# A change to a kernel

A Trainium2 kernel in raw Bass. Each change is traced through the code before it is run; then its result is given, and at the end why.

## The inputs

From the reference program:

~~~python
kernel_name = 'mk_adaln_ffn_d2_seqx_r8_b6a31a'
~~~

The reference program's inputs, by name, type and shape:

~~~text
x: float32 [8, 128, 128]
cond_1024: float32 [8, 128]
L0_cond_Wx: float32 [128, 128]
L0_cond_Wh: float32 [128, 128]
L0_cond_b: float32 [128]
L0_ffn_Wg: float32 [16, 128]
L0_ffn_W1: float32 [16, 128, 128]
L0_ffn_b1: float32 [16, 128]
L0_ffn_W2: float32 [16, 128, 128]
L0_ffn_b2: float32 [16, 128]
L0_ffn_W3: float32 [16, 128, 128]
L0_ffn_b3: float32 [16, 128]
L1_cond_weight: float32 [128, 128]
L1_ffn_W1: float32 [512, 128]
L1_ffn_b1: float32 [512]
L1_ffn_W2: float32 [128, 512]
L1_ffn_b2: float32 [128]
~~~

## The kernel

This version passes the check below. Parts that the changes do not touch are left out, as marked.

~~~python
from contextlib import ExitStack
import concourse.bass as bass
from concourse import mybir
ALU = mybir.AluOpType
ACT = mybir.ActivationFunctionType
AX_X = mybir.AxisListType.X
F32 = mybir.dt.float32
F32R = mybir.dt.float32r
BF16 = mybir.dt.bfloat16
P = 128
BATCH = 8
STEPS = 128
TOKENS = BATCH * STEPS
TILES = TOKENS // P
STEPS_PER_TILE = P // BATCH
BANK = 512
EXPERTS = 16
GROUPS = 4
TOP_GROUPS = 2
TOP_EXPERTS = 4
ROUTE_SCALE = 2.5
QB = 127.0
HIDDEN = 512
HB = HIDDEN // P
# ... lines 25 to 70 stand in the diff
        if kind == "W":
            return n // EXPERTS in ready_weights
# ... lines 73 to 84 stand in the diff
            if first + n - 1 == i:
# ... lines 86 to 124 stand in the diff
def bank_of(kind, i):
    if kind in ("SCORES", "WT", "Q"):
        return M
    if kind in ("X", "HP"):
        return R1 if i == TILES - 1 else R0
    return R1 if i == TILES - 1 else M
def bank_uses():
    count, place = [0, 0, 0], {}
    for kind, i in SCHEDULE:
        if kind in ("SCORES", "WT", "X", "Q", "HP", "T2", "OUT"):
            b = bank_of(kind, i)
# ... lines 136 to 139 left out
def adaln_ffn(nc, x_nat, xT, h0T, Wx, Wh, bh, WgT, W1T, W3T, W2T, b1T, b3T, b2e,
              condT, Wc, F1T, F2T, fb1, fb2, we_dram, out):
    with ExitStack() as ctx:
        def sb(name, shape, dt=F32):
            return ctx.enter_context(nc.sbuf_tensor(name, shape, dt))
        def psum(name):
            return ctx.enter_context(nc.psum_tensor(name, [P, BANK], F32))
        def sem(name):
            return ctx.enter_context(nc.semaphore(name))
        xT_sb = sb("xT_sb", [P, TOKENS])
        xn_sb = None
        h0_sb = sb("h0_sb", [P, BATCH])
        wx_sb, wh_sb = sb("wx_sb", [P, P]), sb("wh_sb", [P, P])
        bh_sb = sb("bh_sb", [1, P])
        ones_row = sb("ones_row", [1, BANK])
        hs = sb("hs", [P, TOKENS])
        hs_hi, hs_lo = sb("hs_hi", [P, TOKENS], F32R), sb("hs_lo", [P, TOKENS], F32R)
        w1_sb, w3_sb = sb("w1_sb", [P, EXPERTS * P]), sb("w3_sb", [P, EXPERTS * P])
        w2_sb = sb("w2_sb", [P, EXPERTS * P])
        w1_hi, w1_lo = sb("w1_hi", [P, EXPERTS * P], F32R), sb("w1_lo", [P, EXPERTS * P], F32R)
        w3_hi, w3_lo = sb("w3_hi", [P, EXPERTS * P], F32R), sb("w3_lo", [P, EXPERTS * P], F32R)
        b1_sb, b1_half, b3_sb = sb("b1_sb", [P, EXPERTS]), sb("b1_half", [P, EXPERTS]), sb("b3_sb", [P, EXPERTS])
        b2e_sb = sb("b2e_sb", [EXPERTS, P])
        wg_sb = sb("wg_sb", [P, EXPERTS])
        gate_t = sb("gate_t", [P, 4, 256])
        hid = sb("hid", [P, H_RING, 256])
        we_bc = sb("we_bc", [P, 2, EXPERTS, 256])
# ... lines 167 to 182 stand in the diff
        wc_sb, wc2 = sb("wc_sb", [P, P]), sb("wc2", [P, P])
        neg_half, d_sum, dT = sb("neg_half", [P, BATCH]), sb("d_sum", [P, BATCH]), sb("dT", [P, BATCH])
        dT_rep = sb("dT_rep", [P, P])
# ... lines 186 to 221 stand in the diff
        def wait_filled(eng, kind, i):
            b, n = USES[(kind, i)]
            eng.wait_ge(filled[b], n + 1)
        def wait_free(eng, kind, i):
            b, n = USES[(kind, i)]
            if n:
                eng.wait_ge(freed[b], n)
        def wait_read(eng, kind, i):
            b, n = USES[(kind, i)]
            eng.wait_ge(freed[b], n + 1)
        def tile_cols(i):
            return slice(i * P, (i + 1) * P)
        def chunk_cols(c):
            first, n = CHUNKS[c]
            return slice(first * P, (first + n) * P)
        def expert_cols(e):
            return slice(e * P, (e + 1) * P)
# ... lines 239 to 248 stand in the diff
            sp.dma_start(f2_sb[:], F2T).then_inc(l1_in, 16)
            sp.dma_start(w2_sb[:], W2T).then_inc(gate_in, 16)
            for kind, n in SCHEDULE:
                if kind == "WB":
                    first, k = CHUNKS[n]
                    cols = chunk_cols(n)
                    wait_read(sp, "WT", first + k - 1)
                    sp.dma_start(we_dram[:, cols], weT[:, cols]).then_inc(we_stored, 16)
                    sp.wait_ge(we_stored, 16 * (n + 1))
                    if n >= 2:
                        sp.wait_ge(hid_weighted, EXPERTS * (n - 1))
                    for q in range(4):
                        sp.dma_start(we_bc[:, n % 2, 4 * q:4 * q + 4, 0:k * P],
                                     we_dram[4 * q:4 * q + 4, cols].rearrange("(o e) t -> o e t", o=1)
                                     .broadcast_to([P, 4, k * P])).then_inc(we_loaded[n % 2], 16)
                if kind == "OUT":
                    wait_read(sp, "OUT", n)
                    sp.dma_start(out[n], out_sb[:, n, :]).then_inc(stored, 16)
            sp.wait_ge(stored, 16 * TILES)
        @block.gpsimd
        def _(pool):
            pool.memset(ones_row[:], 1.0).then_inc(ones_ready, 1)
            pool.memset(ident[:], 0.0).then_inc(ident_zero, 1)
            pool.wait_ge(ident_zero, 1)
            pool.affine_select(out=ident[:], in_=ident[:], compare_op=ALU.not_equal, fill=1.0,
                               base=0, pattern=[[-1, P]], channel_multiplier=1).then_inc(ident_ready, 1)
# ... lines 275 to 283 stand in the diff
                                       ALU.pow).then_inc(exp_ready, 1)
                if kind == "A":
                    w = chunk_of(n)[1] * P
                    pool.wait_ge(tanh_ready, n + 1)
                    pool.tensor_scalar(gate_t[:, n % 4, 0:w], gate_t[:, n % 4, 0:w], 1.0, 0.5,
                                       ALU.add, ALU.mult).then_inc(sig_ready, 1)
                if kind == "W":
                    c, e = divmod(n, EXPERTS)
                    w = chunk_of(n)[1] * P
                    pool.wait_ge(hid_ready, n + 1)
                    pool.wait_ge(we_loaded[c % 2], 64 * (c // 2 + 1))
                    pool.tensor_tensor(hid[:, n % H_RING, 0:w], hid[:, n % H_RING, 0:w],
                                       we_bc[:, c % 2, e, 0:w], ALU.mult).then_inc(hid_weighted, 1)
        @block.scalar
        def _(act):
            act.dma_start(bh_sb[:], bh).then_inc(xw_in, 16)
            act.dma_start(h0_sb[:], h0T).then_inc(rnn_in, 16)
            act.dma_start(b1_sb[:], b1T).then_inc(bias_in, 16)
            act.dma_start(b3_sb[:], b3T).then_inc(bias_in, 16)
            act.dma_start(wg_sb[:], WgT).then_inc(gate_in, 16)
            act.dma_start(b2e_sb[:], b2e).then_inc(gate_in, 16)
            act.dma_start(cond_sb[:], condT).then_inc(l1_in, 16)
            act.dma_start(wc_sb[:], Wc).then_inc(l1_in, 16)
            act.dma_start(fb1_bc[:], fb1.broadcast_to([P, HIDDEN])).then_inc(l1_in, 16)
            act.dma_start(fb2_bc[:], fb2.broadcast_to([P, P])).then_inc(l1_in, 16)
            for kind, n in SCHEDULE:
                if kind == "RNN":
                    cols = slice(n * BATCH, (n + 1) * BATCH)
                    bank, at = divmod(n * BATCH, BANK)
                    act.wait_ge(z_ready, n + 1)
                    act.activation(hs[:, cols], rnn_ps[bank][:, at:at + BATCH], ACT.Tanh).then_inc(h_ready, 1)
                if kind == "A":
                    e = n % EXPERTS
                    w = chunk_of(n)[1] * P
                    if n == 0:
                        act.wait_ge(b1_halved, 1)
# ... lines 320 to 325 stand in the diff
        @block.vector
        def _(dve):
            links = [0]
            def link(ins):
                links[0] += 1
                ins.then_inc(chain, 1)
                dve.wait_ge(chain, links[0])
            dve.memset(zeros16[:], 0.0)
            dve.memset(gmax[:], -1.0)
# ... lines 335 to 390 stand in the diff
                if kind == "SPLIT":
                    cols = chunk_cols(n)
                    dve.wait_ge(h_ready, (CHUNKS[n][0] + CHUNKS[n][1]) * STEPS_PER_TILE)
# ... lines 394 to 413 stand in the diff
                if kind == "B":
                    e = n % EXPERTS
                    w = chunk_of(n)[1] * P
                    h = hid[:, n % H_RING, 0:w]
                    if n >= H_RING:
                        dve.wait_ge(y_done, n - H_RING + 1)
                    dve.wait_ge(sig_ready, n + 1)
                    dve.scalar_tensor_tensor(out=h, in0=a_ps[n % 2][:, 0:w], scalar=b1_sb[:, e:e + 1],
                                             in1=gate_t[:, n % 4, 0:w], op0=ALU.add, op1=ALU.mult).then_inc(p_done, 1)
                    dve.wait_ge(p_done, n + 1)
                    dve.wait_ge(b_ready, n + 1)
                    dve.scalar_tensor_tensor(out=h, in0=b_ps[n % 2][:, 0:w], scalar=b3_sb[:, e:e + 1],
                                             in1=h, op0=ALU.add, op1=ALU.mult).then_inc(hid_ready, 1)
                if kind == "FIN":
# ... lines 428 to 434 stand in the diff
                    dve.tensor_tensor(zT[:, cols].rearrange("p (t b) -> p t b", b=BATCH),
                                      x1T[:, cols].rearrange("p (t b) -> p t b", b=BATCH),
                                      ysT[:].rearrange("p (o b) -> p o b", o=1).broadcast_to([P, w // BATCH, BATCH]),
# ... lines 438 to 474 stand in the diff
                    dve.scalar_tensor_tensor(out=out_sb[:, n, :], in0=banks[b][:, 0:P], scalar=deq[:, 2 * n + 1:2 * n + 2],
                                             in1=x1b[:, n, :], op0=ALU.mult, op1=ALU.add).then_inc(freed[b], 1)
# ... lines 477 to 497 stand in the diff
                w = CHUNKS[c][1] * P
                if CHUNKS[c][1] == 1:
                    return pe.matmul(ps[:, 0:w], w32[:, ex], hs[:, cols], start=True, stop=True)
                pe.matmul(ps[:, 0:w], lo[:, ex], hs_hi[:, cols], start=True, stop=False)
                pe.matmul(ps[:, 0:w], hi[:, ex], hs_lo[:, cols], start=False, stop=False)
                return pe.matmul(ps[:, 0:w], hi[:, ex], hs_hi[:, cols], start=False, stop=True)
            for kind, n in SCHEDULE:
# ... lines 505 to 532 stand in the diff
                    c = n // EXPERTS
                    if n == 0:
# ... lines 535 to 541 stand in the diff
                    products(a_ps[n % 2], w1_sb, w1_hi, w1_lo, n).then_inc(a_ready, 1)
                if kind == "B":
                    if n >= 2:
                        pe.wait_ge(hid_ready, n - 1)
                    products(b_ps[n % 2], w3_sb, w3_hi, w3_lo, n).then_inc(b_ready, 1)
# ... lines 547 to 552 stand in the diff
                    pe.matmul(y_ps[:, 0:w], w2_sb[:, expert_cols(e)], hid[:, n % H_RING, 0:w],
                              start=(e == 0), stop=False).then_inc(y_done, 1)
                if kind == "FIN":
                    wait_read(pe, "WT", CHUNKS[n][0] + CHUNKS[n][1] - 1)
                    pe.matmul(y_ps[:, 0:CHUNKS[n][1] * P], b2e_sb[:], weT[:, chunk_cols(n)],
                              start=False, stop=True).then_inc(chunk_y, 1)
                if kind == "X":
                    bank = banks[bank_of(kind, n)]
                    c = next(k for k, (first, m) in enumerate(CHUNKS) if first <= n < first + m)
                    pe.wait_ge(x1_ready, c + 1)
                    wait_free(pe, kind, n)
                    pe.transpose(bank[:, 0:P], x1T[:, tile_cols(n)], ident[:])
                    pe.matmul(bank[:, P:2 * P], zT[:, tile_cols(n)], wc_sb[:], start=True, stop=True,
                              skip_group_check=True).then_inc(filled[bank_of(kind, n)], 1)
                if kind == "Q":
                    pe.wait_ge(q_ready, n + 1)
                    wait_free(pe, kind, n)
                    pe.transpose(m_ps[:, 0:P // 2].bitcast(BF16), q_bf[:, n % 2, :], ident_bf[:]).then_inc(filled[M], 1)
                if kind == "HP":
                    b = bank_of(kind, n)
                    wait_read(pe, "Q", n)
                    wait_free(pe, kind, n)
                    pe.matmul(banks[b][:], qT[:, n % 2, :], f1_q[:], start=True, stop=True).then_inc(filled[b], 1)
                if kind == "T2":
                    b = bank_of(kind, n)
                    pe.wait_ge(q2_ready, n + 1)
                    wait_free(pe, kind, n)
                    for k in range(HB):
                        last = pe.transpose(banks[b][:, k * P // 2:(k + 1) * P // 2].bitcast(BF16),
                                            q2_bf[:, n % 2, k * P:(k + 1) * P], ident_bf[:])
                    last.then_inc(filled[b], 1)
                if kind == "OUT":
                    b = bank_of(kind, n)
                    wait_read(pe, "T2", n)
                    wait_free(pe, kind, n)
                    for k in range(HB):
                        last = pe.matmul(banks[b][:, 0:P], q2T[:, n % 2, k * P:(k + 1) * P], f2_q[:, k, :],
# ... lines 590 to 631 left out
~~~

## The check

Each version is built for the chip and then run in the instruction-level simulator with its race detector on. The run must end, and the outputs must be finite and agree with the reference within bounds. A version can fail by a data race, a semaphore race, a deadlock, NaN or inf, wrong values, a read of memory that it has not written, or a refusal by the build. The simulator fills memory that was never written with NaN and refuses most reads of bytes that still belong to an earlier tile.

## Change 1, to the kernel above

~~~diff
--- before.py
+++ after.py
@@ -25,46 +25,55 @@
 MAGIC = 1.5 * 2.0 ** 23
 E_CONST = 2.718281828459045
 CHUNKS = [(0, 1), (1, 1), (2, 2), (4, 2), (6, 2)]
+LAST_CHUNK = len(CHUNKS) - 1
 JOBS = len(CHUNKS) * EXPERTS
 H_RING = 24
-W_LAG = 13
+W_LAG = 14
 Y_LAG = W_LAG + 2
 QUOTA = 0.43
-GATE_STEPS = 14
+GATE_STAGES = 21
+GATE_WAIT = 9
+GATE_TAIL_US = 5.0
+SETUP_STAGES = 10
+SETUP_STEP = 20
+GATE_PACE = 2
+L1_STAGES = ("X", "AMAX1", "SCALE1", "RECIP1", "ROUND1", "INT1", "Q", "HP", "GELU",
+             "AMAX2", "SCALE2", "RECIP2", "ROUND2", "INT2", "T2", "OUT")
 def chunk_of(j):
     return CHUNKS[j // EXPERTS]
-def build_schedule():
-    pieces = []
-    pos_l1 = {}
-    def at(k, kind, n):
-        pos_l1.setdefault(k, []).append((kind, n))
+def piece_cost(kind, n):
+    if kind in ("A", "B"):
+        return 0.213 if chunk_of(n)[1] == 1 else 0.321
+    if kind == "Y":
+        return 0.213 * chunk_of(n)[1]
+    return {"X": 0.32, "HP": 0.21, "T2": 0.2, "OUT": 0.2, "FIN": 0.2}.get(kind, 0.0)
+def expert_pieces():
+    pieces, later = [], []
     for k in range(JOBS + Y_LAG):
+        own = []
         if k < JOBS:
-            pieces += [("A", k), ("B", k)]
+            own += [("A", k), ("B", k)]
         if 0 <= k - W_LAG < JOBS:
-            pieces.append(("W", k - W_LAG))
+            own.append(("W", k - W_LAG))
         j = k - Y_LAG
         if j >= 0:
-            pieces.append(("Y", j))
-            if j % EXPERTS == EXPERTS - 1:
-                c = j // EXPERTS
-                pieces.append(("FIN", c))
-                for n in range(CHUNKS[c][1]):
-                    i = CHUNKS[c][0] + n
-                    for d, kind in enumerate(("X", "Q", "HP", "GELU", "Q2", "T2", "OUT")):
-                        at(k + 1 + d + 3 * n, kind, i)
-        for entry in pos_l1.pop(k, []):
-            pieces.append(entry)
-    for k in sorted(pos_l1):
-        pieces += pos_l1[k]
+            own.append(("Y", j))
+        for piece in own:
+            pieces.append(piece)
+            if later:
+                pieces.append(later.pop(0))
+        if j >= 0 and j % EXPERTS == EXPERTS - 1:
+            c = j // EXPERTS
+            pieces.append(("FIN", c))
+            first, n = CHUNKS[c]
+            for d in range(len(L1_STAGES) + n - 1):
+                for m in range(n):
+                    if 0 <= d - m < len(L1_STAGES):
+                        later.append((L1_STAGES[d - m], first + m))
+    return pieces + later
+def build_schedule():
+    pieces = expert_pieces()
     schedule, ready_chunks, ready_weights = [], set(), set()
-    credit, nxt = 0.0, 0
-    def cost(kind, n):
-        if kind in "AB":
-            return 0.213 if chunk_of(n)[1] == 1 else 0.321
-        if kind == "Y":
-            return 0.213 * chunk_of(n)[1]
-        return {"X": 0.32, "HP": 0.21, "T2": 0.2, "OUT": 0.2}.get(kind, 0.05)
     def open_now(kind, n, t):
         if kind == "A":
             return n // EXPERTS in ready_chunks
@@ -73,12 +82,6 @@
         if kind == "X":
             return t > STEPS // 2
         return True
-    def weights(i):
-        schedule.append(("WT", i))
-        for c, (first, n) in enumerate(CHUNKS):
-            if first + n - 1 == i:
-                schedule.append(("WB", c))
-                ready_weights.add(c)
     def tile_done(i):
         schedule.append(("SCORES", i))
         for c, (first, n) in enumerate(CHUNKS):
@@ -86,39 +89,43 @@
                 if n > 1:
                     schedule.append(("SPLIT", c))
                 ready_chunks.add(c)
+    def gate(stage):
+        schedule.append(("GATE", stage))
+        if (stage + 1) % GATE_STAGES == 0:
+            c = stage // GATE_STAGES
+            for i in range(CHUNKS[c][0], sum(CHUNKS[c])):
+                schedule.append(("WT", i))
+            schedule.append(("WB", c))
+            ready_weights.add(c)
+    credit, nxt, stage = 0.0, 0, 0
     for t in range(STEPS):
         schedule.append(("RNN", t))
         if t and t % STEPS_PER_TILE == 0:
             tile_done(t // STEPS_PER_TILE - 1)
-        since = t - GATE_STEPS + 6
-        if since > 0 and since % STEPS_PER_TILE == 0:
-            schedule.append(("GATE", since // STEPS_PER_TILE - 1))
-        since = t - GATE_STEPS
-        if since > 0 and since % STEPS_PER_TILE == 0:
-            weights(since // STEPS_PER_TILE - 1)
         credit = min(credit + QUOTA, 2 * QUOTA)
         while nxt < len(pieces) and credit > 0 and open_now(*pieces[nxt], t):
-            credit -= cost(*pieces[nxt])
+            credit -= piece_cost(*pieces[nxt])
             schedule.append(pieces[nxt])
             nxt += 1
+        if 0 <= t - SETUP_STEP < SETUP_STAGES:
+            schedule.append(("SETUP", t - SETUP_STEP))
+        for _ in range(GATE_PACE):
+            c = stage // GATE_STAGES
+            if c < LAST_CHUNK and t >= sum(CHUNKS[c]) * STEPS_PER_TILE + GATE_WAIT:
+                gate(stage)
+                stage += 1
     tile_done(TILES - 1)
-    done = [i for kind, i in schedule if kind == "WT"]
-    gates = [i for kind, i in schedule if kind == "GATE"]
     spent = 0.0
-    owed = [(2.0 if i < TILES - 1 else 4.5, "GATE", i) for i in range(TILES) if i not in gates]
-    owed += [(4.0 if i < TILES - 1 else 8.0, "WT", i) for i in range(TILES) if i not in done]
-    owed.sort()
-    while nxt < len(pieces) or owed:
-        if owed and (spent >= owed[0][0] or nxt == len(pieces) or not open_now(*pieces[nxt], STEPS)):
-            _, kind, i = owed.pop(0)
-            if kind == "WT":
-                weights(i)
-            else:
-                schedule.append((kind, i))
-            continue
+    while nxt < len(pieces):
         schedule.append(pieces[nxt])
-        spent += cost(*pieces[nxt])
+        spent += piece_cost(*pieces[nxt])
         nxt += 1
+        if spent > GATE_TAIL_US and stage < len(CHUNKS) * GATE_STAGES:
+            gate(stage)
+            stage += 1
+        while nxt < len(pieces) and not open_now(*pieces[nxt], STEPS):
+            gate(stage)
+            stage += 1
     return schedule
 SCHEDULE = build_schedule()
 M, R0, R1 = range(3)
@@ -167,16 +174,12 @@
         weT = sb("weT", [EXPERTS, TOKENS])
         e_const = sb("e_const", [P, EXPERTS])
         neg_scores, exp_neg = sb("neg_scores", [P, TILES, EXPERTS]), sb("exp_neg", [P, TILES, EXPERTS])
-        s_gate = sb("s_gate", [P, EXPERTS])
-        gmax = sb("gmax", [P, 8])
-        top8 = sb("top8", [P, 8])
-        above, equal, before = (sb(n, [P, EXPERTS]) for n in ("above", "equal", "before"))
-        n_above = sb("n_above", [P, 1])
-        fits = sb("fits", [P, EXPERTS])
-        g_sel, e_sel = sb("g_sel", [P, GROUPS]), sb("e_sel", [P, EXPERTS])
-        masked = sb("masked", [P, EXPERTS])
+        s_gate, masked, w_raw = (sb(n, [P, 2, EXPERTS]) for n in ("s_gate", "masked", "w_raw"))
+        gmax, top8 = sb("gmax", [P, 2, 8]), sb("top8", [P, 2, 8])
+        above, equal, before, fits = (sb(n, [P, 2, EXPERTS]) for n in ("above", "equal", "before", "fits"))
+        g_sel, e_sel = sb("g_sel", [P, 2, GROUPS]), sb("e_sel", [P, 2, EXPERTS])
+        n_above, w_sum, w_inv = (sb(n, [P, 2]) for n in ("n_above", "w_sum", "w_inv"))
         zeros16 = sb("zeros16", [P, EXPERTS])
-        w_raw, w_sum, w_inv = sb("w_raw", [P, EXPERTS]), sb("w_sum", [P, 1]), sb("w_inv", [P, 1])
         we = sb("we", [P, TILES, EXPERTS])
         x1T, zT = sb("x1T", [P, TOKENS]), sb("zT", [P, TOKENS])
         cond_sb, ysT, ys2 = sb("cond_sb", [P, BATCH]), sb("ysT", [P, BATCH]), sb("ys2", [P, BATCH])
@@ -186,36 +189,36 @@
         demod = sb("demod", [P, P])
         f1_sb, f2_sb = sb("f1_sb", [P, HIDDEN]), sb("f2_sb", [P, HIDDEN])
         f1_q, f2_q = sb("f1_q", [P, HIDDEN], BF16), sb("f2_q", [P, HB, P], BF16)
-        f_abs, f_scale, f_inv, f_scale_q = (sb(n, [P, 2]) for n in ("f_abs", "f_scale", "f_inv", "f_scale_q"))
+        f_abs, f_scale, f_inv = (sb(n, [P, 2]) for n in ("f_abs", "f_scale", "f_inv"))
         fb1_bc, fb2_bc = sb("fb1_bc", [P, HIDDEN]), sb("fb2_bc", [P, P])
         ident, ident_bf, ones_sq = sb("ident", [P, P]), sb("ident_bf", [P, P], BF16), sb("ones_sq", [P, P])
         x1b = sb("x1b", [P, TILES, P])
-        o_sb, q_f = sb("o_sb", [P, P]), sb("q_f", [P, P])
+        o_sb, q_f = sb("o_sb", [P, 2, P]), sb("q_f", [P, 2, P])
         q_bf, qT = sb("q_bf", [P, 2, P], BF16), sb("qT", [P, 2, P], BF16)
-        amax, xs, xinv = (sb(n, [P, 2 * TILES]) for n in ("amax", "xs", "xinv"))
-        x127, deq = sb("x127", [P, 2 * TILES]), sb("deq", [P, 2 * TILES])
+        amax, step, inv_step, deq = (sb(n, [P, 2 * TILES]) for n in ("amax", "step", "inv_step", "deq"))
         hp = sb("hp", [P, 4, HIDDEN])
-        q2_f, q2_bf, q2T = sb("q2_f", [P, HIDDEN]), sb("q2_bf", [P, 2, HIDDEN], BF16), sb("q2T", [P, 2, HIDDEN], BF16)
+        q2_f, q2_bf, q2T = sb("q2_f", [P, 2, HIDDEN]), sb("q2_bf", [P, 2, HIDDEN], BF16), sb("q2T", [P, 2, HIDDEN], BF16)
         out_sb = sb("out_sb", [P, TILES, P])
         rnn_ps = [psum("rnn0"), psum("rnn1")]
         a_ps, b_ps = [psum("a0"), psum("a1")], [psum("b0"), psum("b1")]
         y_ps, m_ps = psum("y_ps"), psum("m_ps")
         banks = [m_ps, rnn_ps[0], rnn_ps[1]]
-        rnn_in, xw_in, moe_in, gate_in, l1_in, bias_in = (sem(n) for n in (
-            "rnn_in", "xw_in", "moe_in", "gate_in", "l1_in", "bias_in"))
+        rnn_in, xw_in, x_in, moe_in, gate_in, l1_in, bias_in = (sem(n) for n in (
+            "rnn_in", "xw_in", "x_in", "moe_in", "gate_in", "l1_in", "bias_in"))
         ident_zero, ident_ready, ones_sq_ready, ones_ready, const_ready = (sem(n) for n in (
             "ident_zero", "ident_ready", "ones_sq_ready", "ones_ready", "const_ready"))
         z_ready, h_ready = sem("z_ready"), sem("h_ready")
-        w_split, hs_split = sem("w_split"), sem("hs_split")
+        w1_split, w3_hi_ready, w3_split, hs_split = (sem(n) for n in ("w1_split", "w3_hi_ready", "w3_split", "hs_split"))
         b1_halved = sem("b1_halved")
         a_ready, b_ready, tanh_ready, sig_ready = (sem(n) for n in ("a_ready", "b_ready", "tanh_ready", "sig_ready"))
         p_done, hid_ready, hid_weighted, y_done = (sem(n) for n in ("p_done", "hid_ready", "hid_weighted", "y_done"))
         chunk_y, x1_ready = sem("chunk_y"), sem("x1_ready")
-        exp_ready, we_ready = sem("exp_ready"), sem("we_ready")
+        exp_ready = sem("exp_ready")
+        gate_step = sem("gate_step")
         we_stored, we_loaded = sem("we_stored"), [sem("we_loaded0"), sem("we_loaded1")]
         filled = [sem(f"filled{n}") for n in range(3)]
         freed = [sem(f"freed{n}") for n in range(3)]
-        pre_pe, pre_dve, pre_pool = sem("pre_pe"), sem("pre_dve"), sem("pre_pool")
+        setup_pe, setup_dve, setup_pool = sem("setup_pe"), sem("setup_dve"), sem("setup_pool")
         q_ready, gelu_ready = sem("q_ready"), sem("gelu_ready")
         q2_ready, stored = sem("q2_ready"), sem("stored")
         chain = sem("chain")
@@ -239,10 +242,10 @@
         block = ctx.enter_context(nc.Block())
         @block.sync
         def _(sp):
-            sp.dma_start(xT_sb[:, 0:BANK], xT[:, 0:BANK]).then_inc(xw_in, 16)
+            sp.dma_start(xT_sb[:, 0:P], xT[:, 0:P]).then_inc(xw_in, 16)
             sp.dma_start(wx_sb[:], Wx).then_inc(xw_in, 16)
             sp.dma_start(wh_sb[:], Wh).then_inc(rnn_in, 16)
-            sp.dma_start(xT_sb[:, BANK:TOKENS], xT[:, BANK:TOKENS]).then_inc(rnn_in, 16)
+            sp.dma_start(xT_sb[:, P:TOKENS], xT[:, P:TOKENS]).then_inc(x_in, 16)
             sp.dma_start(w1_sb[:], W1T).then_inc(moe_in, 16)
             sp.dma_start(w3_sb[:], W3T).then_inc(moe_in, 16)
             sp.dma_start(f1_sb[:], F1T).then_inc(l1_in, 16)
@@ -275,9 +278,14 @@
             pool.memset(e_const[:], E_CONST).then_inc(const_ready, 1)
             pool.memset(neg_half[:], -0.5).then_inc(const_ready, 1)
             pool.wait_ge(const_ready, 2)
-            pool.wait_ge(pre_dve, 2)
-            pool.tensor_tensor(dT[:], d_sum[:], neg_half[:], ALU.pow).then_inc(pre_pool, 1)
+            for q in range(EXPERTS * P // BANK):
+                cols = slice(q * BANK, (q + 1) * BANK)
+                pool.wait_ge(w3_hi_ready, q + 1)
+                pool.tensor_tensor(w3_lo[:, cols], w3_sb[:, cols], w3_hi[:, cols].bitcast(F32), ALU.subtract).then_inc(w3_split, 1)
             for kind, n in SCHEDULE:
+                if (kind, n) == ("SETUP", 3):
+                    pool.wait_ge(setup_dve, 4)
+                    pool.tensor_tensor(dT[:], d_sum[:], neg_half[:], ALU.pow).then_inc(setup_pool, 1)
                 if kind == "SCORES":
                     wait_read(pool, "SCORES", n)
                     pool.tensor_tensor(exp_neg[:, n, :], e_const[:], neg_scores[:, n, :],
@@ -320,6 +328,10 @@
                     act.wait_ge(a_ready, n + 1)
                     act.activation(gate_t[:, n % 4, 0:w], a_ps[n % 2][:, 0:w], ACT.Tanh,
                                    bias=b1_half[:, e:e + 1], scale=0.5).then_inc(tanh_ready, 1)
+                if kind == "T2":
+                    b = bank_of(kind, n)
+                    wait_filled(act, kind, n)
+                    act.activation(q2T[:, n % 2, :], banks[b][:, 0:HIDDEN // 2].bitcast(BF16), ACT.Copy).then_inc(freed[b], 1)
                 if kind == "GELU":
                     wait_read(act, "HP", n)
                     act.activation(hp[:, n % 4, :], hp[:, n % 4, :], ACT.Gelu).then_inc(gelu_ready, 1)
@@ -335,56 +347,109 @@
             dve.memset(ones_sq[:], 1.0).then_inc(ones_sq_ready, 1)
             dve.wait_ge(bias_in, 32)
             dve.tensor_scalar(b1_half[:], b1_sb[:], 0.5, None, ALU.mult).then_inc(b1_halved, 1)
-            dve.wait_ge(l1_in, 96)
-            link(dve.tensor_scalar(ysT[:], cond_sb[:], float(P) ** -0.5, None, ALU.mult))
-            dve.tensor_tensor(ys2[:], ysT[:], ysT[:], ALU.mult)
-            dve.tensor_tensor(wc2[:], wc_sb[:], wc_sb[:], ALU.mult)
-            dve.tensor_reduce(f_abs[:, 0:1], f1_sb[:], AX_X, ALU.add, apply_absolute_value=True)
-            link(dve.tensor_reduce(f_abs[:, 1:2], f2_sb[:], AX_X, ALU.add, apply_absolute_value=True))
-            dve.wait_ge(ident_ready, 1)
-            dve.tensor_copy(ident_bf[:], ident[:]).then_inc(pre_dve, 1)
-            dve.wait_ge(pre_dve, 1)
-            dve.wait_ge(pre_pe, 1)
-            dve.tensor_scalar(d_sum[:], m_ps[:, 0:BATCH], 1e-8, None, ALU.add).then_inc(pre_dve, 1)
-            link(dve.tensor_scalar(f_scale[:], m_ps[:, BATCH:BATCH + 2], 1.0 / (P * HIDDEN), 1e-5, ALU.mult, ALU.max))
-            dve.tensor_scalar(f_scale_q[:], f_scale[:], 1.0 / QB, None, ALU.mult)
-            link(dve.reciprocal(f_inv[:], f_scale[:]))
-            for k, (src, dst) in enumerate(((f1_sb[:], f1_q[:]), (f2_sb[:], f2_q[:].rearrange("p a b -> p (a b)")))):
-                link(dve.tensor_scalar(src, src, f_inv[:, k:k + 1], MAGIC, ALU.mult, ALU.add))
-                link(dve.tensor_scalar(src, src, MAGIC, -1.0, ALU.subtract, ALU.max))
-                link(dve.tensor_scalar(dst, src, 1.0, None, ALU.min))
-            dve.wait_ge(pre_pool, 1)
-            dve.tensor_copy(dT_rep[:].rearrange("p (t b) -> p t b", b=BATCH),
-                            dT[:].rearrange("p (o b) -> p o b", o=1).broadcast_to([P, STEPS_PER_TILE, BATCH])).then_inc(pre_dve, 1)
-            dve.wait_ge(pre_pe, 2)
-            dve.tensor_copy(demod[:], m_ps[:, 0:P]).then_inc(pre_dve, 1)
             dve.wait_ge(moe_in, 32)
-            for src, hi, lo in ((w1_sb, w1_hi, w1_lo), (w3_sb, w3_hi, w3_lo)):
-                for q in range(4):
-                    cols = slice(q * BANK, (q + 1) * BANK)
-                    link(dve.tensor_copy(hi[:, cols], src[:, cols]))
-                    dve.tensor_tensor(lo[:, cols], src[:, cols], hi[:, cols].bitcast(F32), ALU.subtract).then_inc(w_split, 1)
-            def select_top(values, n, k, sel):
-                link(dve.max(top8[:], values))
-                least = top8[:, k - 1:k]
-                v = values[:, 0:n]
-                dve.tensor_scalar(above[:, 0:n], v, least, None, ALU.is_gt)
-                link(dve.tensor_scalar(equal[:, 0:n], v, least, None, ALU.is_equal))
-                dve.tensor_reduce(n_above[:], above[:, 0:n], AX_X, ALU.add)
-                link(dve.tensor_tensor_scan(before[:, 0:n], equal[:, 0:n], zeros16[:, 0:n], 0.0, ALU.add, ALU.add))
-                link(dve.tensor_scalar(fits[:, 0:n], before[:, 0:n], n_above[:], float(k), ALU.add, ALU.is_le))
-                link(dve.tensor_tensor(fits[:, 0:n], fits[:, 0:n], equal[:, 0:n], ALU.mult))
-                link(dve.tensor_tensor(sel, fits[:, 0:n], above[:, 0:n], ALU.add))
-            def by_group(ap):
-                return ap.rearrange("p (g e) -> p g e", g=GROUPS)
-            def quantise_scale(slot):
-                a = slice(slot, slot + 1)
-                which = slice(slot % 2, slot % 2 + 1)
-                link(dve.tensor_scalar(xs[:, a], amax[:, a], 1e-5, None, ALU.max))
-                dve.tensor_scalar(deq[:, a], xs[:, a], f_scale_q[:, which], None, ALU.mult)
-                link(dve.reciprocal(xinv[:, a], xs[:, a]))
-                link(dve.tensor_scalar(x127[:, a], xinv[:, a], QB, None, ALU.mult))
+            for q in range(EXPERTS * P // BANK):
+                cols = slice(q * BANK, (q + 1) * BANK)
+                dve.tensor_copy(w3_hi[:, cols], w3_sb[:, cols]).then_inc(w3_hi_ready, 1)
+                link(dve.tensor_copy(w1_hi[:, cols], w1_sb[:, cols]))
+                dve.tensor_tensor(w1_lo[:, cols], w1_sb[:, cols], w1_hi[:, cols].bitcast(F32), ALU.subtract).then_inc(w1_split, 1)
+            def setup_stage(d):
+                if d == 0:
+                    dve.wait_ge(l1_in, 96)
+                    dve.wait_ge(ident_ready, 1)
+                    dve.tensor_copy(ident_bf[:], ident[:])
+                    dve.tensor_tensor(wc2[:], wc_sb[:], wc_sb[:], ALU.mult)
+                    return dve.tensor_scalar(ysT[:], cond_sb[:], float(P) ** -0.5, None, ALU.mult)
+                if d == 1:
+                    dve.tensor_reduce(f_abs[:, 0:1], f1_sb[:], AX_X, ALU.add, apply_absolute_value=True)
+                    return dve.tensor_tensor(ys2[:], ysT[:], ysT[:], ALU.mult)
+                if d == 2:
+                    return dve.tensor_reduce(f_abs[:, 1:2], f2_sb[:], AX_X, ALU.add, apply_absolute_value=True)
+                if d == 3:
+                    dve.wait_ge(setup_pe, 1)
+                    dve.tensor_scalar(d_sum[:], y_ps[:, 0:BATCH], 1e-8, None, ALU.add)
+                    return dve.tensor_scalar(f_scale[:], y_ps[:, BATCH:BATCH + 2], 1.0 / (P * HIDDEN), 1e-5, ALU.mult, ALU.max)
+                if d == 4:
+                    return dve.reciprocal(f_inv[:], f_scale[:])
+                f2_flat = f2_q[:].rearrange("p a b -> p (a b)")
+                if d == 5:
+                    dve.tensor_scalar(f1_sb[:], f1_sb[:], f_inv[:, 0:1], MAGIC, ALU.mult, ALU.add)
+                    return dve.tensor_scalar(f2_sb[:], f2_sb[:], f_inv[:, 1:2], MAGIC, ALU.mult, ALU.add)
+                if d == 6:
+                    dve.tensor_scalar(f1_sb[:], f1_sb[:], MAGIC, -1.0, ALU.subtract, ALU.max)
+                    return dve.tensor_scalar(f2_sb[:], f2_sb[:], MAGIC, -1.0, ALU.subtract, ALU.max)
+                if d == 7:
+                    dve.tensor_scalar(f1_q[:], f1_sb[:], 1.0, None, ALU.min)
+                    return dve.tensor_scalar(f2_flat, f2_sb[:], 1.0, None, ALU.min)
+                if d == 8:
+                    dve.wait_ge(setup_pool, 1)
+                    return dve.tensor_copy(dT_rep[:].rearrange("p (t b) -> p t b", b=BATCH),
+                                           dT[:].rearrange("p (o b) -> p o b", o=1).broadcast_to([P, STEPS_PER_TILE, BATCH]))
+                dve.wait_ge(setup_pe, 2)
+                return dve.tensor_copy(demod[:], y_ps[:, 0:P])
+            def select_stage(d, n, values, width, k, sel):
+                v = values[:, 0:n, 0:width]
+                least = top8[:, 0:n, k - 1:k].broadcast_to([P, n, width])
+                gt, eq, bf, ft = (m[:, 0:n, 0:width] for m in (above, equal, before, fits))
+                if d == 0:
+                    for i in range(n):
+                        ins = dve.max(top8[:, i, :], values[:, i, :])
+                elif d == 1:
+                    dve.tensor_tensor(gt, v, least, ALU.is_gt)
+                    ins = dve.tensor_tensor(eq, v, least, ALU.is_equal)
+                elif d == 2:
+                    ins = dve.tensor_reduce(n_above[:, 0:n], gt, AX_X, ALU.add)
+                elif d == 3:
+                    for i in range(n):
+                        ins = dve.tensor_tensor_scan(before[:, i, 0:width], equal[:, i, 0:width], zeros16[:, 0:width],
+                                                     n_above[:, i:i + 1], ALU.add, ALU.add)
+                elif d == 4:
+                    ins = dve.scalar_tensor_tensor(out=ft, in0=bf, scalar=float(k), in1=eq, op0=ALU.is_le, op1=ALU.mult)
+                else:
+                    ins = dve.tensor_tensor(sel, ft, gt, ALU.add)
+                return ins
+            def gate_stage(c, d):
+                first, n = CHUNKS[c]
+                s, m = s_gate[:, 0:n, :], masked[:, 0:n, :]
+                by_group = lambda ap: ap.rearrange("p n (g e) -> p (n g) e", g=GROUPS)
+                g = g_sel[:, 0:n, :].rearrange("p n (g o) -> p (n g) o", o=1).broadcast_to([P, n * GROUPS, EXPERTS // GROUPS])
+                if d == 0:
+                    dve.wait_ge(exp_ready, first + n)
+                    return dve.tensor_scalar(s, exp_neg[:, first:first + n, :], 1.0, None, ALU.add)
+                if d == 1:
+                    return dve.reciprocal(s, s)
+                if d == 2:
+                    return dve.tensor_reduce(gmax[:, 0:n, 0:GROUPS], s.rearrange("p n (g e) -> p n g e", g=GROUPS), AX_X, ALU.max)
+                if d < 9:
+                    return select_stage(d - 3, n, gmax, GROUPS, TOP_GROUPS, g_sel[:, 0:n, :])
+                if d == 9:
+                    return dve.tensor_tensor(by_group(m), by_group(s), g, ALU.mult)
+                if d == 10:
+                    return dve.scalar_tensor_tensor(out=by_group(m), in0=g, scalar=-1.0, in1=by_group(m),
+                                                    op0=ALU.add, op1=ALU.add)
+                if d < 17:
+                    return select_stage(d - 11, n, masked, EXPERTS, TOP_EXPERTS, e_sel[:, 0:n, :])
+                if d == 17:
+                    return dve.tensor_tensor(w_raw[:, 0:n, :], e_sel[:, 0:n, :], s, ALU.mult)
+                if d == 18:
+                    return dve.tensor_reduce(w_sum[:, 0:n], w_raw[:, 0:n, :], AX_X, ALU.add)
+                if d == 19:
+                    return dve.reciprocal(w_inv[:, 0:n], w_sum[:, 0:n])
+                return dve.scalar_tensor_tensor(out=we[:, first:first + n, :], in0=w_raw[:, 0:n, :], scalar=ROUTE_SCALE,
+                                                in1=w_inv[:, 0:n].rearrange("p (n o) -> p n o", o=1).broadcast_to([P, n, EXPERTS]),
+                                                op0=ALU.mult, op1=ALU.mult)
+            marks = {}
+            def mark(ins, key):
+                links[0] += 1
+                ins.then_inc(chain, 1)
+                marks[key] = links[0]
+            def after(key):
+                dve.wait_ge(chain, marks[key])
             for kind, n in SCHEDULE:
+                if kind == "SETUP":
+                    if n:
+                        dve.wait_ge(setup_dve, n)
+                    setup_stage(n).then_inc(setup_dve, 1)
                 if kind == "SCORES":
                     wait_filled(dve, kind, n)
                     dve.tensor_scalar(neg_scores[:, n, :], m_ps[:, 0:EXPERTS], -1.0, None, ALU.mult).then_inc(freed[M], 1)
@@ -394,20 +459,10 @@
                     link(dve.tensor_copy(hs_hi[:, cols], hs[:, cols]))
                     dve.tensor_tensor(hs_lo[:, cols], hs[:, cols], hs_hi[:, cols].bitcast(F32), ALU.subtract).then_inc(hs_split, 1)
                 if kind == "GATE":
-                    dve.wait_ge(exp_ready, n + 1)
-                    link(dve.tensor_scalar(s_gate[:], exp_neg[:, n, :], 1.0, None, ALU.add))
-                    link(dve.reciprocal(s_gate[:], s_gate[:]))
-                    link(dve.tensor_reduce(gmax[:, 0:GROUPS], by_group(s_gate[:]), AX_X, ALU.max))
-                    select_top(gmax[:], GROUPS, TOP_GROUPS, g_sel[:])
-                    g = g_sel[:].rearrange("p (g o) -> p g o", o=1).broadcast_to([P, GROUPS, EXPERTS // GROUPS])
-                    link(dve.tensor_tensor(by_group(masked[:]), by_group(s_gate[:]), g, ALU.mult))
-                    link(dve.scalar_tensor_tensor(out=by_group(masked[:]), in0=g, scalar=-1.0, in1=by_group(masked[:]),
-                                                  op0=ALU.add, op1=ALU.add))
-                    select_top(masked[:], EXPERTS, TOP_EXPERTS, e_sel[:])
-                    link(dve.tensor_tensor(w_raw[:], e_sel[:], s_gate[:], ALU.mult))
-                    link(dve.tensor_reduce(w_sum[:], w_raw[:], AX_X, ALU.add))
-                    link(dve.reciprocal(w_inv[:], w_sum[:]))
-                    dve.tensor_scalar(we[:, n, :], w_raw[:], w_inv[:], ROUTE_SCALE, ALU.mult, ALU.mult).then_inc(we_ready, 1)
+                    c, d = divmod(n, GATE_STAGES)
+                    if n:
+                        dve.wait_ge(gate_step, n)
+                    gate_stage(c, d).then_inc(gate_step, 1)
                 if kind == "WT":
                     wait_filled(dve, kind, n)
                     dve.tensor_copy(weT[:, tile_cols(n)], m_ps[0:EXPERTS, 0:P]).then_inc(freed[M], 1)
@@ -428,7 +483,7 @@
                     cols = chunk_cols(n)
                     w = CHUNKS[n][1] * P
                     if n == 0:
-                        dve.wait_ge(rnn_in, 48)
+                        dve.wait_ge(x_in, 16)
                         dve.wait_ge(xw_in, 48)
                     dve.wait_ge(chunk_y, n + 1)
                     link(dve.tensor_tensor(x1T[:, cols], y_ps[:, 0:w], xT_sb[:, cols], ALU.add))
@@ -438,37 +493,44 @@
                                       ALU.mult).then_inc(x1_ready, 1)
                 if kind == "X":
                     bank = banks[bank_of(kind, n)]
-                    if n == 0:
-                        dve.wait_ge(l1_in, 96)
                     wait_filled(dve, kind, n)
                     dve.tensor_tensor(x1b[:, n, :], bank[:, 0:P], fb2_bc[:], ALU.add)
-                    dve.tensor_tensor(o_sb[:], bank[:, P:2 * P], demod[:], ALU.mult).then_inc(freed[bank_of(kind, n)], 1)
-                    wait_read(dve, kind, n)
-                    link(dve.tensor_reduce(amax[:, 2 * n:2 * n + 1], o_sb[:], AX_X, ALU.max, apply_absolute_value=True))
-                    quantise_scale(2 * n)
-                    link(dve.tensor_scalar(q_f[:], o_sb[:], x127[:, 2 * n:2 * n + 1], MAGIC, ALU.mult, ALU.add))
-                    dve.tensor_scalar(q_bf[:, n % 2, :], q_f[:], MAGIC, None, ALU.subtract).then_inc(q_ready, 1)
+                    dve.tensor_tensor(o_sb[:, n % 2, :], bank[:, P:2 * P], demod[:], ALU.mult).then_inc(freed[bank_of(kind, n)], 1)
+                which = 0 if kind.endswith("1") else 1
+                one = slice(2 * n + which, 2 * n + which + 1)
+                if kind == "AMAX1":
+                    wait_read(dve, "X", n)
+                    mark(dve.tensor_reduce(amax[:, one], o_sb[:, n % 2, :], AX_X, ALU.max, apply_absolute_value=True), (kind, n))
+                if kind == "AMAX2":
+                    dve.wait_ge(gelu_ready, n + 1)
+                    mark(dve.tensor_reduce(amax[:, one], hp[:, n % 4, :], AX_X, ALU.max, apply_absolute_value=True), (kind, n))
+                if kind in ("SCALE1", "SCALE2"):
+                    after((f"AMAX{which + 1}", n))
+                    mark(dve.tensor_scalar(step[:, one], amax[:, one], 1e-5, 1.0 / QB, ALU.max, ALU.mult), (kind, n))
+                if kind in ("RECIP1", "RECIP2"):
+                    after((f"SCALE{which + 1}", n))
+                    dve.tensor_scalar(deq[:, one], step[:, one], f_scale[:, which:which + 1], None, ALU.mult)
+                    mark(dve.reciprocal(inv_step[:, one], step[:, one]), (kind, n))
+                if kind == "ROUND1":
+                    after(("RECIP1", n))
+                    mark(dve.tensor_scalar(q_f[:, n % 2, :], o_sb[:, n % 2, :], inv_step[:, one], MAGIC, ALU.mult, ALU.add), (kind, n))
+                if kind == "ROUND2":
+                    after(("RECIP2", n))
+                    mark(dve.tensor_scalar(q2_f[:, n % 2, :], hp[:, n % 4, :], inv_step[:, one], MAGIC, ALU.mult, ALU.add), (kind, n))
+                if kind == "INT1":
+                    after(("ROUND1", n))
+                    dve.tensor_scalar(q_bf[:, n % 2, :], q_f[:, n % 2, :], MAGIC, QB, ALU.subtract, ALU.min).then_inc(q_ready, 1)
+                if kind == "INT2":
+                    after(("ROUND2", n))
+                    dve.tensor_scalar(q2_bf[:, n % 2, :], q2_f[:, n % 2, :], MAGIC, QB, ALU.subtract, ALU.min).then_inc(q2_ready, 1)
                 if kind == "Q":
                     wait_filled(dve, kind, n)
-                    dve.tensor_scalar(qT[:, n % 2, :], m_ps[:, 0:P // 2].bitcast(BF16), -QB - 1.0, QB,
-                                      ALU.max, ALU.min).then_inc(freed[M], 1)
+                    dve.tensor_copy(qT[:, n % 2, :], m_ps[:, 0:P // 2].bitcast(BF16)).then_inc(freed[M], 1)
                 if kind == "HP":
                     wait_filled(dve, kind, n)
                     b = bank_of(kind, n)
                     dve.scalar_tensor_tensor(out=hp[:, n % 4, :], in0=banks[b][:], scalar=deq[:, 2 * n:2 * n + 1],
                                              in1=fb1_bc[:], op0=ALU.mult, op1=ALU.add).then_inc(freed[b], 1)
-                if kind == "Q2":
-                    s = 2 * n + 1
-                    dve.wait_ge(gelu_ready, n + 1)
-                    link(dve.tensor_reduce(amax[:, s:s + 1], hp[:, n % 4, :], AX_X, ALU.max, apply_absolute_value=True))
-                    quantise_scale(s)
-                    link(dve.tensor_scalar(q2_f[:], hp[:, n % 4, :], x127[:, s:s + 1], MAGIC, ALU.mult, ALU.add))
-                    dve.tensor_scalar(q2_bf[:, n % 2, :], q2_f[:], MAGIC, None, ALU.subtract).then_inc(q2_ready, 1)
-                if kind == "T2":
-                    b = bank_of(kind, n)
-                    wait_filled(dve, kind, n)
-                    dve.tensor_scalar(q2T[:, n % 2, :], banks[b][:, 0:HIDDEN // 2].bitcast(BF16), -QB - 1.0, QB,
-                                      ALU.max, ALU.min).then_inc(freed[b], 1)
                 if kind == "OUT":
                     b = bank_of(kind, n)
                     wait_filled(dve, kind, n)
@@ -477,21 +539,13 @@
         @block.tensor
         def _(pe):
             pe.wait_ge(xw_in, 48)
-            pe.matmul(rnn_ps[0][:], wx_sb[:], xT_sb[:, 0:BANK], start=True, stop=False, skip_group_check=True)
             pe.wait_ge(ones_ready, 1)
-            pe.matmul(rnn_ps[0][:], bh_sb[:], ones_row[:], start=False, stop=False, skip_group_check=True)
-            def second_bank():
-                pe.matmul(rnn_ps[1][:], wx_sb[:], xT_sb[:, BANK:TOKENS], start=True, stop=False, skip_group_check=True)
-                pe.matmul(rnn_ps[1][:], bh_sb[:], ones_row[:], start=False, stop=False, skip_group_check=True)
-            def demodulation():
-                pe.wait_ge(ones_sq_ready, 1)
-                pe.wait_ge(pre_dve, 1)
-                pe.matmul(m_ps[:, 0:BATCH], wc2[:], ys2[:], start=True, stop=True, skip_group_check=True)
-                pe.matmul(m_ps[:, BATCH:BATCH + 2], ones_sq[:], f_abs[:], start=True, stop=True,
-                          skip_group_check=True).then_inc(pre_pe, 1)
-            def demod_rows():
-                pe.wait_ge(pre_dve, 3)
-                pe.transpose(m_ps[:, 0:P], dT_rep[:], ident[:]).then_inc(pre_pe, 1)
+            def rnn_inputs(i):
+                at = i * P % BANK
+                ps = rnn_ps[i * P // BANK][:, at:at + P]
+                pe.matmul(ps, wx_sb[:], xT_sb[:, tile_cols(i)], start=(at == 0), stop=False, skip_group_check=True)
+                pe.matmul(ps, bh_sb[:], ones_row[:, 0:P], start=False, stop=False, skip_group_check=True)
+            rnn_inputs(0)
             def products(ps, w32, hi, lo, j):
                 c, e = divmod(j, EXPERTS)
                 cols, ex = chunk_cols(c), expert_cols(e)
@@ -505,28 +559,35 @@
                 if kind == "RNN":
                     bank, at = divmod(n * BATCH, BANK)
                     if n == 0:
-                        pe.wait_ge(rnn_in, 48)
+                        pe.wait_ge(rnn_in, 32)
                     else:
                         pe.wait_ge(h_ready, n)
                     prev = h0_sb[:] if n == 0 else hs[:, (n - 1) * BATCH:n * BATCH]
                     pe.matmul(rnn_ps[bank][:, at:at + BATCH], wh_sb[:], prev, start=False, stop=True,
                               skip_group_check=True).then_inc(z_ready, 1)
-                    if n == 0:
-                        second_bank()
-                    if n == 8:
-                        demodulation()
-                    if n == 14:
-                        demod_rows()
+                    if n == 2:
+                        pe.wait_ge(x_in, 16)
+                    if 2 <= n < 2 + TILES - 1:
+                        rnn_inputs(n - 1)
+                if (kind, n) == ("SETUP", 2):
+                    pe.wait_ge(ones_sq_ready, 1)
+                    pe.wait_ge(setup_dve, 3)
+                    pe.matmul(y_ps[:, 0:BATCH], wc2[:], ys2[:], start=True, stop=True, skip_group_check=True)
+                    pe.matmul(y_ps[:, BATCH:BATCH + 2], ones_sq[:], f_abs[:], start=True, stop=True,
+                              skip_group_check=True).then_inc(setup_pe, 1)
+                if (kind, n) == ("SETUP", 8):
+                    pe.wait_ge(setup_dve, 9)
+                    pe.transpose(y_ps[:, 0:P], dT_rep[:], ident[:]).then_inc(setup_pe, 1)
                 if kind == "SCORES":
                     if n == 0:
                         pe.wait_ge(gate_in, 48)
-                        pe.wait_ge(pre_dve, 4)
                     if n == TILES - 1:
                         pe.wait_ge(h_ready, STEPS)
                     wait_free(pe, kind, n)
                     pe.matmul(m_ps[:, 0:EXPERTS], hs[:, tile_cols(n)], wg_sb[:], start=True, stop=True).then_inc(filled[M], 1)
                 if kind == "WT":
-                    pe.wait_ge(we_ready, n + 1)
+                    c = next(k for k, (first, m) in enumerate(CHUNKS) if first <= n < first + m)
+                    pe.wait_ge(gate_step, (c + 1) * GATE_STAGES)
                     wait_free(pe, kind, n)
                     pe.transpose(m_ps[0:EXPERTS, 0:P], we[:, n, :], ident[:]).then_inc(filled[M], 1)
                 if kind == "A":
@@ -535,7 +596,8 @@
                         pe.wait_ge(moe_in, 32)
                     if CHUNKS[c][1] > 1:
                         first_big = min(k for k, ch in enumerate(CHUNKS) if ch[1] > 1)
-                        pe.wait_ge(w_split, 8)
+                        pe.wait_ge(w1_split, EXPERTS * P // BANK)
+                        pe.wait_ge(w3_split, EXPERTS * P // BANK)
                         pe.wait_ge(hs_split, c - first_big + 1)
                     if n >= 2:
                         pe.wait_ge(p_done, n - 1)
@@ -547,6 +609,8 @@
                 if kind == "Y":
                     c, e = divmod(n, EXPERTS)
                     w = chunk_of(n)[1] * P
+                    if n == 0:
+                        pe.wait_ge(setup_dve, SETUP_STAGES)
                     if e == 0 and c:
                         pe.wait_ge(x1_ready, c)
                     pe.wait_ge(hid_weighted, n + 1)
~~~

### Trace

1. Hunks in order.
- Constants: `W_LAG` 14 (`Y_LAG` 16), gate, setup and `L1_STAGES` constants; `expert_pieces` interleaves layer-1 stages.
- `weights` removed; `gate` emits GATE stages, WT and WB; SETUP pieces at t = 20..29.
- Gate buffers, `o_sb`, `q_f`, `q2_f` gain a dim of 2; new `step`, `inv_step`; semaphores `x_in`, `w1_split`, `w3_hi_ready`, `w3_split`, `gate_step`, `setup_*`.
- SP: the xT load splits at column 128, the rest on `x_in`.
- Pool: writes `w3_lo` (F32R); pow at SETUP 3.
- ACT: T2 copy from PSUM to `q2T`.
- DVE: weight split first, staged setup on `y_ps`, staged gate, staged quantisation.
- PE: `rnn_inputs` per tile, setup matmuls in `y_ps`, waits on `gate_step`, `w1_split`, `w3_split`, `setup_dve`.

2. Load counts. `xw_in`: xT[0:128], Wx, bh = 48. `rnn_in`: Wh, h0 = 32. `x_in` = 16. `l1_in`: f1, f2, cond, wc, fb1, fb2 = 96. Every wait names the full total.

3. Written-bits in `rnn_ps`. Tile 0 has start=True on columns 0:128 and clears bank 0's bits. Tiles 1..3 go in after RNN steps 2..4 with start=False. By the Trainium skill, PSUM — Partial Sum Buffer, such a matmul overwrites where the bit is clear, then the bias adds. Tile 4 (step 5) has `at == 0` and opens bank 1; tiles 5..7 follow by step 8. The earliest consumer of these is step 16. The sums are right.

4. Bank conflict in `rnn_ps[0]`? At n=2 the PE issues the matmul that raises `z_ready` to 3, then `pe.wait_ge(x_in, 16)`, then `rnn_inputs(1)`, which writes `rnn_ps[0][:, 128:256]`. ACT does `act.wait_ge(z_ready, n + 1)` and reads `rnn_ps[0][:, 16:24]` on all 128 partitions.
- The PE's last wait on ACT was `h_ready >= 2`, covering step 1's tanh only. `x_in` is a DMA semaphore.
- The write to columns 128:256 and step 2's read are therefore unordered and sit in the same bank and quadrants.
- n=3: tile 2 writes columns 256:384 against the read of 24:32. n=4: tile 3 writes 384:512 against the read of 32:40.
- n=5..8 target bank 1 while ACT reads bank 0, which is clean.
- The same PSUM page states that two engines on one bank × quadrant collide even at disjoint columns, and that guarding goes by bank.
- The removed `second_bank()` wrote `rnn_ps[1]` during a read of `rnn_ps[0]`, a different bank, so this overlap is new. No line closes it: a PSUM bank conflict.

5. Weight split. Pool waits `w3_hi_ready >= q+1`, raised behind DVE's `moe_in` 32, so `w3_sb` and `w3_hi` are ordered. PE waits 4 and 4 (16·128/512), and B follows A on the PE. The Trainium skill does not say whether GpSimd may write a float32r output; that stays open as a build risk. The T2 copy reads bf16 from PSUM on ACT and writes SBUF, a legal pairing.

6. Schedule, for setup deadlock. Chunk 0 opens at t=16. Credit 0.86 places A0 B0 A1 B1 A2, then about two pieces a step. A14 lands near t=28; W0 needs `ready_weights`.
- Gate chunk 0 starts at t = 16+9 = 25 with two stages a step. Stage 20 falls at t=35, then WT0 and WB0.
- SETUP 0..9 at t=20..29 all precede Y0.
- SETUP 2: PE waits `setup_dve` 3; DVE stage 3 waits `setup_pe` 1. Pool waits 4; stage 8 waits `setup_pool`. PE SETUP 8 waits 9; stage 9 waits `setup_pe` 2.
- Each wait is met by the same or an earlier piece, so no cycle forms.

7. `y_ps` in setup. The second start=True clears bits only, and the data in 0:8 stays. The transpose waits `setup_dve` 9, after the stage-3 reads. Y0 waits `setup_dve` 10, after the `demod` copy. At stage 3, `d_sum` carries no increment of its own; Pool's wait rests on the following `f_scale` instruction in DVE's queue, as do `wc2` and `ident_bf` at stage 0. With the removed `pre_dve` 4 wait, SCORES loses nothing, since setup left `m_ps`.

8. Gate stages. Each stage waits `gate_step >= n`, so reads follow writes one stage back.
- Stage map: 3..8 and 11..16 give d = 0..5.
- `gmax[:]` is memset to -1 over the new shape; columns 4:8 stay -1.
- The scan seeded with `n_above` gives n_above plus the running count, equal to the old sum.
- `s.rearrange` to four dims is three free dims. `g_sel[:, 0:n, :]` merges (n g) contiguously.
- WT waits `(c+1)*21`.
- Chunk 1 starts at t=41, chunk 2 at 73, chunk 3 at 105, ending at t=115 with `stage` at 84. Chunk 4's stages 84..104 run in the tail, forced before W64 by the `while not open_now` loop.
- SCORES 5 is at t=96, before 105, so `exp_ready` is reachable.

9. Layer-1 interleave. A two-tile chunk queues 32 stages, drained one per own piece at four pieces per k, so 8 values of k, before the next FIN 16 later. The order is X(a), AMAX1(a), X(b), and so on.
- `marks` are set before `after` reads them.
- Slots `n % 2` separate the pair.
- T2(a) then OUT(a) both use M. PE's OUT waits `wait_read(pe, "T2", n)`, which ACT raises.

10. `freed[M]` now has two incrementing engines, ACT and DVE. Can a wait be met by the wrong one? Use n+1 is filled only after `wait_free` sees `freed >= n+1`, so increments stay serial. `q2T[:, n % 2]` is rewritten by ACT only after its fill, behind the previous OUT on the PE. `qT` and `o_sb` reuse is covered by the fill waits.

11. X gating. `open_now` holds X until t > 64. R0 writes at t ≥ 65 follow `h_ready >= 65` on the PE, after the last ACT read of bank 0. Tile 7 on R1 follows `h_ready` 128.

12. Values. `step` = max(amax, 1e-5)/127, `deq` = step·f_scale, `inv_step` = 127/xs: equal to the old up to rounding. The lower clamp of -128 is gone, but rounded values reach about -127 at most. `gate_t` waits lie partly in lines left out and are unchanged. SBUF growth is about 3.5 KiB.

13. Weighing. The unordered PE writes into `rnn_ps[0]` at steps 2..4, against ACT's tanh reads of that bank, are missing an order on every schedule and are met within the first five RNN steps. The float32r output on GpSimd would be met earlier, at the build, but no rule shown forbids it. The bytes in step 4 are disjoint, so a detector working by address alone would let the run pass. The forecast is a data race by PSUM bank conflict.

Verdict before the run: it fails with a data race (chance of passing: 36 in 100).

### Result

The version failed with a data race.

~~~text
PsumBankConflict: PSUM bank conflict (core 0): Activation READ(rnn0) and the earlier PE WRITE(rnn0) both use PSUM bank 0, partitions 0-31, and nothing orders them: the earlier instruction is PE instruction #6 and engine Activation is only synchronized with PE instructions through #5.
Prior Instruction I-2088 :  PE Matmult wait:S[x_in]>=16 out=[dt.float32@rnn0_set+128:[[512, 128], [1, 128]]] in=[dt.float32@xT_sb_set+128:[[1024, 128], [1, 128]], dt.float32@wx_sb_set:[[128, 128], [1, 128]]] start_tensor_calc=False stop_tensor_calc=False tile_size=(128, 128) tile_position=(0, 0) 
Current Instruction I-570 : ACT Activation wait:S[z_ready]>=3 out=[dt.float32@hs_set+16:[[1024, 128], [1, 8]]] in=[dt.float32@rnn0_set+16:[[512, 128], [1, 8]], 0, 1, 0] func=ActivationFunctionType.Tanh  update:S[h_ready]++1
~~~

## Trying a fix

Step 4 of the trace found this. PE #6 is the `wx_sb` product of `rnn_inputs(1)` into `rnn0` column 128, and the Activation reads `rnn0` columns 16 to 23 after `z_ready` 3, which PE #5 raises. The steps 3 and 4 writes share the slip.

~~~diff
--- before.py
+++ after.py
@@ -564,10 +564,10 @@
                         pe.wait_ge(h_ready, n)
                     prev = h0_sb[:] if n == 0 else hs[:, (n - 1) * BATCH:n * BATCH]
-                    pe.matmul(rnn_ps[bank][:, at:at + BATCH], wh_sb[:], prev, start=False, stop=True,
-                              skip_group_check=True).then_inc(z_ready, 1)
                     if n == 2:
                         pe.wait_ge(x_in, 16)
                     if 2 <= n < 2 + TILES - 1:
                         rnn_inputs(n - 1)
+                    pe.matmul(rnn_ps[bank][:, at:at + BATCH], wh_sb[:], prev, start=False, stop=True,
+                              skip_group_check=True).then_inc(z_ready, 1)
                 if (kind, n) == ("SETUP", 2):
                     pe.wait_ge(ones_sq_ready, 1)
~~~

Each `rnn_inputs` now follows the wait for `h_ready` n, so step n-1's read is over, and precedes the matmul that raises `z_ready` to n+1, so step n's read comes later. Counts and written-bits stay the same, and tiles 1 to 7 are still ready before step 16. Step 2 merely waits for `x_in`, an independent load. The remaining risk is a fault hidden behind this early stop, in the staged gate or quantisation, where recounting found none. Chance of passing: 82 in 100.

The patched version passed the check.

The pass confirms the order: the input writes of tiles 1 to 3 to `rnn_ps[0]` now each lie between two of ACT's reads; the patched version was not run on a chip. The patch cures the fault. It gives up the overlap of the input matmuls with the tanh of steps 2 to 8, though steps 5 to 8 write bank 1 and needed no new order, and step 2 now waits for `x_in`. Calling `rnn_inputs(1)` to `rnn_inputs(3)` before the loop instead of in it, behind the wait for `x_in`, would also order the writes (not run).

## Why change 1 failed

The deciding rule comes from the Trainium skill, PSUM — Partial Sum Buffer: two engines on one bank × quadrant collide even at disjoint columns. On a chip that raises `PSUM_COLLISION` and can corrupt the read whenever the two overlap (not run).

Before the change, bank 0 was filled ahead of step 0, and `second_bank()` wrote `rnn_ps[1]` while ACT read the other bank.

The trace in hindsight. Step 4 decided it. Steps 8, 9 and 12 each hold a false remark, none bearing on the verdict. Step 8 says that the `while not open_now` loop forces chunk 4's gate stages before W64. The tail begins at A64 or before, `spent` passes `GATE_TAIL_US` within about five values of k, and one stage then follows each piece, so all 21 are placed before W64 at k = 78 without that loop. Step 9's drain at four pieces per k, over 8 values of k, holds only for chunk 2. After chunk 3's FIN at k = 79 no A or B pieces remain, so k = 80..95 drain 30 of its 32 stages, and T2 and OUT of tile 5 follow chunk 4's FIN. Chunk 4's stages are appended at the end.

Step 12 was wrong that the `gate_t` waits lie partly in left-out lines. They are printed: ACT's write follows `act.wait_ge(a_ready, n + 1)`, and the PE's A matmuls follow `pe.wait_ge(p_done, n - 1)`, which covers DVE's read of that slot four jobs back.

The results settle two doubts. The build accepted GpSimd's float32r write to `w3_lo` (steps 5 and 13), which the patched version keeps. The detector checks by bank, not by address alone (step 13). The `d_sum` order noted in step 7, resting on DVE's following instruction, also stands in the patched version; that pass settles nothing about the chip.

To carry over. When a change moves matmuls into a loop in which another engine reads PSUM, list the bank each moved matmul writes and the bank being read at that step. Disjoint columns of one bank and quadrant still need a semaphore between the two engines, or a different bank or quadrant.
